# A change to a kernel

A Trainium2 kernel in raw Bass. Each change is traced through the code before it is run; then its result is given, and at the end why.

## The inputs

The reference program's inputs, by name, type and shape:

~~~text
x: float32 [16, 128, 128]
cond_256: float32 [16, 32]
fside_BxS_0: float32 [16, 128]
L0_cond_norm_w: float32 [128, 32]
L0_cond_up_w: float32 [1024, 128]
L0_cond_down_w: float32 [128, 512]
L1_cond_W_t1: float32 [128, 32]
L1_cond_b_t1: float32 [128]
L1_cond_W_t2: float32 [128, 128]
L1_cond_b_t2: float32 [128]
L1_cond_W_c: float32 [768, 128]
L1_cond_b_c: float32 [768]
L1_cond_W_qkv: float32 [384, 128]
L1_cond_b_qkv: float32 [384]
L1_cond_W_o: float32 [128, 128]
L1_cond_b_o: float32 [128]
L1_cond_W_f1: float32 [512, 128]
L1_cond_b_f1: float32 [512]
L1_cond_W_f2: float32 [128, 512]
L1_cond_b_f2: float32 [128]
L2_cond_weight: float32 [128]
L2_cond_bias: float32 [128]
L2_cond_lin_w: float32 [128, 32]
L2_cond_lin_b: float32 [128]
L3_cond_Wd: float32 [128, 128]
L3_cond_bd: float32 [128]
L3_cond_Wu: float32 [128, 128]
L3_cond_bu: float32 [128]
L3_cond_Wdd: float32 [16384, 32]
L3_cond_bdd: float32 [16384]
L3_cond_Wdu: float32 [16384, 32]
L3_cond_bdu: float32 [16384]
~~~

## The kernel

This version passes the check below. Parts that the changes do not touch are left out, as marked.

~~~python
from contextlib import ExitStack
import concourse.bass as bass
from concourse import mybir
ALU = mybir.AluOpType
ACT = mybir.ActivationFunctionType
F32 = mybir.dt.float32
BF16 = mybir.dt.bfloat16
F16 = mybir.dt.float16
AX_X = mybir.AxisListType.X
B = 16
P = 128
D = 128
FF = 512
NF = FF // D
CD = 32
NH = 16
DH = D // NH
GROUP = 4
FAST = (6, 2)
WIDE = (4, 4)
ROW = 64
NCH = NH // 2
NPROD = 6
NROW = NPROD * DH
NROWM = NROW + 3
HB = NH // 2
VW = DH + 2
VN = 128
VPAD = -(-VN // VW) - 1
QD = 32 // 8
ROUND16 = 1536.0
ROUND32 = 12582912.0
SM_SCALE = float(DH) ** -0.5
UP, QKV, WO, WF1, WF2 = 0, 1024, 1408, 1536, 2048
WC, WT2, WD, WU, BDD, BDU, VEC = 2560, 3328, 3456, 3584, 3712, 3840, 3968
NW = 4096
DW_BANK = (3, 4, 5, 6, 3, 4, 1, 2)
STAT_PARTS = (slice(0, 12), slice(12, B))
R_FSIDE, R_BT1, R_BT2, R_BC, R_BO, R_BF1, R_BF2, R_L2W, R_L2B, R_LINB, R_BD, NVEC = (
    0, 16, 17, 18, 24, 25, 29, 30, 31, 32, 33, 34)
G1, B1, G2, B2, A1, A2 = range(6)
def build_program(nc, t_in, out):
    ctx = ExitStack()
    with ctx:
        def sb(name, shape, dt=F32):
            return ctx.enter_context(nc.sbuf_tensor(name, shape, dt))
        def sem(name):
            return ctx.enter_context(nc.semaphore(name))
        bank = [ctx.enter_context(nc.psum_tensor(f"bank{i}", [P, 512], F32)) for i in range(3)]
        s_banks = ctx.enter_context(nc.psum_tensor("s_banks", [P, 2, 512], F32))
        st_banks = ctx.enter_context(nc.psum_tensor("st_banks", [P, 2, 512], F32))
        bank7 = ctx.enter_context(nc.psum_tensor("bank7", [P, 512], F32))
        bk = [bank[0][:, :], bank[1][:, :], bank[2][:, :], s_banks[:, 0, :], s_banks[:, 1, :],
              st_banks[:, 0, :], st_banks[:, 1, :], bank7[:, :]]
# ... lines 55 to 80 left out
        bfa2 = sb("bfa2", [P, B])
        w2 = sb("w2", [P, 1])
        c2 = sb("c2", [P, 2, B])
        bqkv = sb("bqkv", [P, 3 * D])
        bu_row = sb("bu_row", [P, D])
# ... lines 86 to 89 left out
        hl_blocks = sb("hl_blocks", [P, 4, B])
        wd_b = sb("wd_b", [P, B, D])
        wu_b = sb("wu_b", [P, B, D])
        wd_base = sb("wd_base", [P, D])
        wu_base = sb("wu_base", [P, D])
        x = sb("x", [P, B, D])
        x1 = sb("x1", [P, B, D])
# ... lines 97 to 139 left out
        xn3 = sb("xn3", [P, 2, D])
        outT = sb("outT", [P, 2, D])
        wd_now = sb("wd_now", [P, 2, D])
        wu_now = sb("wu_now", [P, 2, D])
        dT = sb("dT", [P, D])
        stack32 = stack[:, :, :, :, :].bitcast(F32)
        names = """ld_up ld_down ld_w ld_vec ld_cond ld_wdd ld_wdu ld_bias out_written ident_ready const_ready
            ident16_ready natT_done upT_ready wts_ready vecT_ready small_done small_ready dsum_ready dtot_done
            wmean_ready wround_ready down16_ready downT_done downT_ready vec1_done scale0_ready z1_ready th1_ready
            s1_ready vec2_done z2_ready th2_ready s2_ready cvec_done cvec_ready aux_ready c2_ready wddt_ready
            hl_ready dw_done dw_ready base_ready ssq_ready ms_ready rinv_ready
            h0_ready hTp_done hT_ready u_done gate_ready hid_ready amax_ready s127_ready qs_ready osc_ready
            hq_ready hqTp_done hqT_ready y_done x1_ready bn1_ready agg_ready var_ready rstd1_ready shift_ready
# ... lines 153 to 155 left out
            xn2_ready h2Tp_done h2T_ready f1_done g2_ready f2_done fT_ready f3_done x3_ready bn3_ready
            mv3_ready ve3_ready rstd3_ready xn3_ready xn3T_done outT_ready wnow_ready dn_done dT_ready up_done
            fin_ready pool_began stack_ready""".split()
        s = {n: sem(n) for n in names}
        s_x = [sem(f"ld_x{g}") for g in range(B // GROUP)]
        def upto(eng, name, n):
            if not isinstance(n, int) or n > 0:
                eng.wait_ge(s[name], n)
        def pipeline(eng, step, lag, first, unroll):
            for t in range(first):
                step(t, t)
            with eng.Fori(0, (B - first) // unroll) as turn:
                for i in range(unroll):
                    step(turn * unroll + (first + i), first + i)
            for t in range(B, B + lag):
                step(t, t)
        def on(t, lo, lag):
            return lo >= lag and not (isinstance(t, int) and t - lag >= B)
        def counted(t):
            return min(t + 1, B) if isinstance(t, int) else t + 1
        def col(ap, t):
            return ap[:, t] if isinstance(t, int) else ap[:, bass.ds(t, 1)]
        def tile(ap, t):
            return ap[:, t, :] if isinstance(t, int) else ap[:, bass.ds(t, 1), :].rearrange("p o d -> p (o d)")
        def pcol(ap, t):
            return ap[:, t:t + 1] if isinstance(t, int) else ap[:, bass.ds(t, 1)]
        def vec(r, n=1):
            return wt[:, VEC + r:VEC + r + n]
        block = ctx.enter_context(nc.Block())
        @block.sync
        def _(sp):
            def rows(a):
                return a.rearrange("(r p) d -> p r d", p=P)
            def nat3(c0, n):
                return nat[:, c0:c0 + n * D].rearrange("p (r d) -> p r d", d=D)
            x_v = t_in["x"].rearrange("b p d -> p b d")
            sp.dma_start(x[:, 0:GROUP, :], x_v[:, 0:GROUP, :]).then_inc(s_x[0], 16)
            sp.dma_start(nat3(UP, 8), rows(t_in["L0_cond_up_w"])).then_inc(s["ld_up"], 16)
            sp.dma_start(down_nat[:, :], t_in["L0_cond_down_w"]).then_inc(s["ld_down"], 16)
            for g in range(1, B // GROUP):
                sp.dma_start(x[:, GROUP * g:GROUP * (g + 1), :], x_v[:, GROUP * g:GROUP * (g + 1), :]).then_inc(s_x[g], 16)
            sp.dma_start(nat3(QKV, 3), rows(t_in["L1_cond_W_qkv"])).then_inc(s["ld_w"], 16)
            sp.dma_start(nat[:, WO:WO + D], t_in["L1_cond_W_o"]).then_inc(s["ld_w"], 16)
            sp.dma_start(nat3(WF1, 4), rows(t_in["L1_cond_W_f1"])).then_inc(s["ld_w"], 16)
            sp.dma_start(nat[:, WF2:WF2 + FF], t_in["L1_cond_W_f2"]).then_inc(s["ld_w"], 16)
            sp.dma_start(nat3(WC, 6), rows(t_in["L1_cond_W_c"])).then_inc(s["ld_w"], 16)
            sp.dma_start(nat[:, WT2:WT2 + D], t_in["L1_cond_W_t2"]).then_inc(s["ld_w"], 16)
            sp.dma_start(nat[:, WD:WD + D], t_in["L3_cond_Wd"]).then_inc(s["ld_w"], 16)
            sp.dma_start(wdd_nat[:, :], t_in["L3_cond_Wdd"].rearrange("(n d) h -> n (d h)", d=D)).then_inc(s["ld_wdd"], 16)
            vrow = nat[:, VEC:VEC + D]
            sp.dma_start(vrow[R_FSIDE:R_FSIDE + B, :], t_in["fside_BxS_0"]).then_inc(s["ld_vec"], 16)
            for r, n, name in ((R_BT1, 1, "L1_cond_b_t1"), (R_BT2, 1, "L1_cond_b_t2"), (R_BC, 6, "L1_cond_b_c"),
                               (R_BO, 1, "L1_cond_b_o"), (R_BF1, 4, "L1_cond_b_f1"), (R_BF2, 1, "L1_cond_b_f2"),
                               (R_L2W, 1, "L2_cond_weight"), (R_L2B, 1, "L2_cond_bias"), (R_LINB, 1, "L2_cond_lin_b"),
                               (R_BD, 1, "L3_cond_bd")):
                sp.dma_start(vrow[r:r + n, :], t_in[name].rearrange("(n d) -> n d", d=D)).then_inc(s["ld_vec"], 16)
            sp.dma_start(nat[:, WU:WU + D], t_in["L3_cond_Wu"]).then_inc(s["ld_vec"], 16)
            sp.dma_start(nat[:, BDD:BDD + D], t_in["L3_cond_bdd"].rearrange("(n d) -> n d", d=D)).then_inc(s["ld_vec"], 16)
            sp.dma_start(nat[:, BDU:BDU + D], t_in["L3_cond_bdu"].rearrange("(n d) -> n d", d=D)).then_inc(s["ld_vec"], 16)
            sp.dma_start(bqkv[:, :], t_in["L1_cond_b_qkv"].rearrange("(o n) -> o n", o=1).broadcast_to([P, 3 * D])
                         ).then_inc(s["ld_bias"], 16)
            sp.dma_start(bu_row[:, :], t_in["L3_cond_bu"].rearrange("(o n) -> o n", o=1).broadcast_to([P, D])
                         ).then_inc(s["ld_bias"], 16)
            sp.dma_start(wdu_nat[:, :], t_in["L3_cond_Wdu"].rearrange("(n d) h -> n (d h)", d=D)).then_inc(s["ld_wdu"], 16)
            out_v = out.rearrange("b p d -> p b d")
            for g in range(B // GROUP):
                sp.wait_ge(s["fin_ready"], GROUP * (g + 1))
                sp.dma_start(out_v[:, 4 * g:4 * g + 4, :], x[:, 4 * g:4 * g + 4, :]).then_inc(s["out_written"], 16)
            sp.wait_ge(s["out_written"], 16 * (B // GROUP))
        @block.gpsimd
        def _(pool):
# ... lines 227 to 241 left out
            def quantise(t, lo):
                if on(t, lo, 2):
                    u = t - 2
                    i = (lo - 2) % 2
                    upto(pool, "hqTp_done", u - 1)
                    pool.wait_ge(s["qs_ready"], u + 1)
                    pool.sem_inc(s["pool_began"], 1)
                    pool.tensor_scalar(hq[:, i, :], hid[:, i, :], qs[:, i:i + 1], ROUND16, ALU.mult, ALU.add
                                       ).then_inc(s["hq_ready"], 1)
            pipeline(pool, quantise, 2, *FAST)
            for n, c in enumerate(STAT_PARTS):
                pool.wait_ge(s["var_ready"], n + 1)
                pool.tensor_tensor(rstd[:, c], vtmp[:, 4, c], neghalf[:, c], ALU.pow).then_inc(s["rstd1_ready"], 1)
                pool.wait_ge(s["rstd1_ready"], n + 1)
                pool.tensor_tensor(shift[:, c], negmean[:, c], rstd[:, c], ALU.mult).then_inc(s["shift_ready"], 1)
            def duplicate(t, lo):
                if on(t, lo, 0):
                    i = lo % 4
                    pool.wait_ge(s["split_ready"], t + 1)
                    pool.sem_inc(s["pool_began"], 1)
                    q, k = stack32[:, i, 0], stack32[:, i, 1]
                    w = DH // 2
                    def at(a, n):
                        return a[:, :, n * w:(n + 1) * w]
                    def twice(a, n):
                        return at(a, n).unsqueeze(2).broadcast_to([P, NH, 2, w])
                    pool.tensor_copy(q[:, :, 3 * w:7 * w].rearrange("p h (r c) -> p h r c", r=2)[:, :, :, 0:w], twice(q, 0))
                    pool.tensor_copy(at(q, 1), at(q, 4))
                    pool.tensor_copy(k[:, :, w:3 * w].rearrange("p h (r c) -> p h r c", r=2), twice(k, 0))
                    pool.tensor_copy(at(k, 3), at(k, 4)).then_inc(s["dup_ready"], 1)
            pipeline(pool, duplicate, 0, *WIDE)
            for n, c in enumerate(STAT_PARTS):
                pool.wait_ge(s["var2_ready"], n + 1)
                pool.tensor_tensor(rstd[:, c], vtmp[:, 4, c], neghalf[:, c], ALU.pow).then_inc(s["rstd2_ready"], 1)
            def adapter(t, lo):
                if on(t, lo, 2):
                    i = (lo - 2) % 2
                    u = t - 2
                    pool.wait_ge(s["ve3_ready"], u + 1)
                    pool.tensor_tensor(rstd3[:, i:i + 1], ve3[:, i:i + 1], neghalf[:, 0:1], ALU.pow
                                       ).then_inc(s["rstd3_ready"], 1)
                if on(t, lo, 4):
                    i = (lo - 4) % 2
                    u = t - 4
                    pool.wait_ge(s["dw_ready"], 8)
                    pool.wait_ge(s["base_ready"], 2)
                    if lo - 4 >= 2:
                        pool.wait_ge(s["up_done"], u - 1)
                    pool.tensor_tensor(wd_now[:, i, :], tile(wd_b, u), wd_base[:, :], ALU.add).then_inc(s["wnow_ready"], 1)
                    pool.tensor_tensor(wu_now[:, i, :], tile(wu_b, u), wu_base[:, :], ALU.add).then_inc(s["wnow_ready"], 1)
            pipeline(pool, adapter, 4, *FAST)
        @block.tensor
        def _(pe):
            pe.wait_ge(s["ident_ready"], 1)
            def turn(b, c0, n=4, rows=P):
                for j in range(n):
                    mm = pe.transpose(bk[b][:, j * D:j * D + rows], nat[0:rows, c0 + j * D:c0 + (j + 1) * D],
                                      ident[0:rows, 0:rows])
                mm.then_inc(s["natT_done"], 1)
            pe.wait_ge(s["ld_cond"], 16 * 4)
            pe.transpose(bk[3][:, 0:B], cond4[:, :, :].rearrange("b q h -> b (q h)"), ident[0:B, 0:B])
            for j, w in enumerate((wt1_nat, normw_nat, linw_nat)):
                mm = pe.transpose(bk[3][0:CD, (j + 1) * D:(j + 2) * D], w[:, :], ident[:, :])
            mm.then_inc(s["small_done"], 1)
            pe.wait_ge(s["ld_up"], 16)
            turn(0, 0)
            turn(1, 512)
            pe.wait_ge(s["small_ready"], 2)
            for j in (1, 0, 2):
                mm = pe.matmul(bk[4][:, j * B:(j + 1) * B], small[:, j, :], condT[0:CD, :], start=True, stop=True)
            mm.then_inc(s["vec1_done"], 1)
            pe.wait_ge(s["dsum_ready"], 1)
            pe.wait_ge(s["const_ready"], 3)
            pe.matmul(bk[2][:, 0:1], ones[:, :], wmean[:, 0:1], start=True, stop=True).then_inc(s["dtot_done"], 1)
            pe.wait_ge(s["ld_w"], 16 * 7)
            turn(6, 1024)
            turn(7, 1536)
# ... lines 319 to 332 left out
            def mlp_a(t, lo):
# ... lines 334 to 371 left out
                if isinstance(t, int) and t == B + 3:
# ... lines 373 to 377 left out
                    mm.then_inc(s["cvec_done"], 1)
            pipeline(pe, mlp_a, 5, *FAST)
            pe.wait_ge(s["hid_ready"], B)
            pe.wait_ge(s["x1_ready"], B)
# ... lines 382 to 387 left out
            def adapter_weights(n):
                w, k = (wdd_t, wdu_t)[n // 4], n % 4
                for j in range(8):
                    mm = pe.matmul(bk[DW_BANK[n]][:, j * 64:(j + 1) * 64],
                                   w[:, :].rearrange("p (a l) -> p l a", l=32)[:, 8 * k + j, :], blocks,
                                   start=True, stop=True)
                mm.then_inc(s["dw_done"], 1)
            def heads(hf):
                for c in range(4):
                    for j in range(2):
                        yield j, c, 4 * hf + c
            def values(u, slot, hf):
                pe.wait_ge(s["probs_ready"], 2 * u + hf + 1)
                v = vaug[:, slot, :, :].rearrange("p h w -> p (h w)")
                for j, c, ch in heads(hf):
                    w = slice((2 * ch + j) * VW, (2 * ch + j) * VW + VN)
                    mm = pe.matmul(bk[7][:, w], probs[:, hf, j, c, :], v[:, w], start=True, stop=True)
                mm.then_inc(s["pv_done"], 1)
            def rows_of(j, n):
                return slice(ROW * j, ROW * j + n)
            def stacked(b, i, which, done):
                for c in range(NCH):
                    mm = pe.transpose(bkb[b][:, c * P:(c + 1) * P],
                                      stack[:, i, which, 2 * c:2 * c + 2, :].rearrange("p h r -> p (h r)"), identb[:, :])
                mm.then_inc(s[done], 1)
            def plain_scores(u, i, hf):
                upto(pe, "max_ready", 2 * u + hf)
                for j, c, ch in heads(hf):
                    r = rows_of(j, NROW)
                    mm = pe.matmul(s_banks[:, j, c * P:(c + 1) * P], qst[r, ch, :], kst[r, i, ch, :],
                                   start=True, stop=True)
                mm.then_inc(s["s_done"], 1)
            def turned_scores(u, i, hf):
                upto(pe, "probs_ready", 2 * u + hf)
                for j, c, ch in heads(hf):
                    r = rows_of(j, NROWM)
                    mm = pe.matmul(st_banks[:, j, c * P:(c + 1) * P], kst[r, i, ch, :], qst2[r, ch, :],
                                   start=True, stop=True)
                mm.then_inc(s["st_done"], 1)
            def attend(t, lo):
# ... lines 428 to 466 left out
                if on(t, lo, 2):
                    if lo == 2:
                        pe.wait_ge(s["dw_ready"], 2)
                    pe.wait_ge(s["kst_ready"], a + 1)
                    pe.wait_ge(s["qst_ready"], a + 1)
# ... lines 472 to 475 left out
                    pe.wait_ge(s["q2_ready"], B)
                    adapter_weights(7)
                if on(t, lo, 4):
                    pe.wait_ge(s["oT_ready"], c + 1)
                    pe.matmul(bk[0][:, 0:P], wt[:, WO:WO + D], oT[:, :], start=True, stop=True).then_inc(s["yp_done"], 1)
                if on(t, lo, 3):
                    if lo == 3:
                        pe.wait_ge(s["dw_ready"], 4)
                    pe.wait_ge(s["q2_ready"], b + 1)
                    turned_scores(b, (lo - 3) % 2, 0)
                if on(t, lo, 4):
                    pe.wait_ge(s["yT_ready"], c + 1)
                    pe.transpose(bk[0][:, 0:P], yT[:, :], ident[:, :]).then_inc(s["y2_done"], 1)
                if on(t, lo, 2):
                    plain_scores(a, (lo - 2) % 2, 1)
                if lo < 2:
                    adapter_weights(2 * lo + 1)
                if on(t, lo, 3):
                    turned_scores(b, (lo - 3) % 2, 1)
                    upto(pe, "o_ready", b)
                    values(b, (lo - 3) % 4, 0)
            pipeline(pe, attend, 4, *WIDE)
            pe.wait_ge(s["probs_ready"], 2 * B)
            pe.wait_ge(s["x2_ready"], B + 1)
            pe.wait_ge(s["dw_ready"], 8)
            def mlp_c(t, lo):
                if on(t, lo, 2):
                    u, i = t - 2, (lo - 2) % 2
                    pe.wait_ge(s["g2_ready"], u + 1)
                    upto(pe, "fT_ready", u)
                    for c in range(NF):
                        mm = pe.matmul(bk[3][:, 0:P], wt[:, WF2 + c * D:WF2 + (c + 1) * D], g2T[:, i, c * P:(c + 1) * P],
                                       start=(c == 0), stop=(c == NF - 1))
                    mm.then_inc(s["f2_done"], 1)
                if on(t, lo, 5):
                    u, i = t - 5, (lo - 5) % 2
                    pe.wait_ge(s["outT_ready"], u + 1)
                    pe.wait_ge(s["wnow_ready"], 2 * u + 2)
                    pe.matmul(bk[6][:, 0:P], wd_now[:, i, :], outT[:, i, :], start=True, stop=True).then_inc(s["dn_done"], 1)
                if on(t, lo, 0):
                    pe.wait_ge(s["xn2_ready"], t + 1)
                    upto(pe, "h2T_ready", t)
                    pe.transpose(bk[0][:, 0:P], xn[:, :], ident[:, :]).then_inc(s["h2Tp_done"], 1)
                if on(t, lo, 1):
                    u, i = t - 1, (lo - 1) % 2
                    pe.wait_ge(s["h2T_ready"], u + 1)
                    if lo - 1 >= 2:
                        pe.wait_ge(s["g2_ready"], u - 1)
                    for c in range(NF):
                        mm = pe.matmul(bk[1 + i][:, c * P:(c + 1) * P], wt[:, WF1 + c * D:WF1 + (c + 1) * D], h2T[:, i, :],
                                       start=True, stop=True)
                    mm.then_inc(s["f1_done"], 1)
                if on(t, lo, 2):
                    u = t - 2
                    pe.wait_ge(s["fT_ready"], u + 1)
                    upto(pe, "x3_ready", u)
                    pe.transpose(bk[4][:, 0:P], fT[:, :], ident[:, :]).then_inc(s["f3_done"], 1)
                if on(t, lo, 4):
                    u, i = t - 4, (lo - 4) % 2
                    pe.wait_ge(s["xn3_ready"], u + 1)
                    upto(pe, "outT_ready", u)
                    pe.transpose(bk[5][:, 0:P], xn3[:, i, :], ident[:, :]).then_inc(s["xn3T_done"], 1)
                if on(t, lo, 5):
                    u, i = t - 5, (lo - 5) % 2
                    pe.wait_ge(s["dT_ready"], u + 1)
                    upto(pe, "fin_ready", u)
                    pe.matmul(bk[7][:, 0:D], dT[:, :], wu_now[:, i, :], start=True, stop=False)
                    pe.matmul(bk[7][:, 0:D], outT[:, i, :], ident[:, :], start=False, stop=True).then_inc(s["up_done"], 1)
            pipeline(pe, mlp_c, 5, *FAST)
        @block.scalar
        def _(act):
            act.dma_start(cond4[:, :, :], t_in["cond_256"].unsqueeze(1).broadcast_to([B, 4, CD])).then_inc(s["ld_cond"], 16)
            act.dma_start(normw_nat[:, :], t_in["L0_cond_norm_w"]).then_inc(s["ld_cond"], 16)
            act.dma_start(wt1_nat[:, :], t_in["L1_cond_W_t1"]).then_inc(s["ld_cond"], 16)
            act.dma_start(linw_nat[:, :], t_in["L2_cond_lin_w"]).then_inc(s["ld_cond"], 16)
            act.wait_ge(s["natT_done"], 2)
            act.copy(wt[:, 512:1024], bk[1]).then_inc(s["upT_ready"], 1)
            act.wait_ge(s["natT_done"], 4)
            act.copy(wt[:, 1536:2048], bk[7]).then_inc(s["wts_ready"], 1)
            act.wait_ge(s["natT_done"], 5)
            act.copy(wt[:, 2048:2560], bk[3]).then_inc(s["wts_ready"], 1)
            act.wait_ge(s["downT_done"], 1)
            act.copy(down_wT[:, :, :].rearrange("p c d -> p (c d)"), bk16[5][:, 0:FF]).then_inc(s["downT_ready"], 1)
            act.wait_ge(s["natT_done"], 6)
            act.copy(wt[:, 2560:3072], bk[2]).then_inc(s["wts_ready"], 1)
            act.wait_ge(s["scale0_ready"], 1)
            def mlp_a(t, lo):
                if on(t, lo, 0):
                    act.wait_ge(s["rinv_ready"], t // GROUP + 1 if isinstance(t, int) else B // GROUP)
                    if lo >= 2:
                        act.wait_ge(s["hTp_done"], t - 1)
                    act.activation(h0[:, lo % 2, :], tile(x, t), ACT.Copy, scale=pcol(rinv, t)).then_inc(s["h0_ready"], 1)
                if on(t, lo, 2):
                    i = (lo - 2) % 2
                    act.wait_ge(s["u_done"], t - 2 + 1)
                    act.activation(gate[:, i, :], bk[3 + i], ACT.Gelu).then_inc(s["gate_ready"], 1)
                if on(t, lo, 0):
                    act.wait_ge(s["hTp_done"], t + 1)
                    act.activation(hT[:, lo % 2, :], bk[0][:, 0:P], ACT.Copy, scale=pcol(scale0, t)).then_inc(s["hT_ready"], 1)
                if on(t, lo, 4):
                    i = (lo - 4) % 2
                    act.wait_ge(s["hqTp_done"], t - 4 + 1)
                    act.activation(hqT[:, i, :], bk16[5][:, 0:FF], ACT.Copy, bias=-ROUND16).then_inc(s["hqT_ready"], 1)
                if isinstance(t, int) and t == B:
                    act.wait_ge(s["natT_done"], 9)
                    act.copy(wt[:, VEC:VEC + NVEC], bk[7][:, 384:384 + NVEC]).then_inc(s["vecT_ready"], 1)
                    act.copy(wt[:, 3584:3968], bk[7][:, 0:384]).then_inc(s["vecT_ready"], 1)
                if isinstance(t, int) and t == B + 1:
                    act.wait_ge(s["z1_ready"], 3)
                    act.wait_ge(s["vecT_ready"], 1)
                    act.activation(z1[:, 1, :], z1[:, 0, :], ACT.Tanh, scale=0.5).then_inc(s["th1_ready"], 1)
                    act.activation(tanb[:, :], z2[:, 1, :], ACT.Tanh, bias=vec(R_LINB)).then_inc(s["th1_ready"], 1)
                if isinstance(t, int) and t == B + 2:
                    act.wait_ge(s["z2_ready"], 1)
                    act.activation(z2[:, 1, :], z2[:, 0, :], ACT.Tanh, scale=0.5).then_inc(s["th2_ready"], 1)
            pipeline(act, mlp_a, 4, *FAST)
            def adapter_out(n):
                act.wait_ge(s["dw_done"], n + 1)
                dst = (wd_b, wu_b)[n // 4][:, :, :].rearrange("p b (q l) -> p l q b", q=4)
                k = n % 4
                act.copy(dst[:, 8 * k:8 * k + 8, :, :], bk[DW_BANK[n]].rearrange("p (l q b) -> p l q b", l=8, q=4)
                         ).then_inc(s["dw_ready"], 1)
            def attend(t, lo):
                b, c = t - 3, t - 4
                if on(t, lo, 0):
# ... lines 601 to 604 left out
                    upto(act, "h1Tp_done", t)
                    act.activation(xn[:, :], tile(x1, t), ACT.Identity, bias=pcol(shift, t), scale=pcol(rstd, t)
                                   ).then_inc(s["xn_ready"], 1)
                if on(t, lo, 2):
                    act.wait_ge(s["qp_done"], t - 2 + 1)
                    act.copy(qst[:, :, :].rearrange("p c k -> p (c k)"), bkb[1]).then_inc(s["qst_ready"], 1)
                if on(t, lo, 0):
                    act.wait_ge(s["h1Tp_done"], t + 1)
                    act.activation(h1T[:, :], bk[0][:, 0:P], ACT.Identity, bias=pcol(cvec[:, B1, :], t),
                                   scale=pcol(cvec[:, G1, :], t)).then_inc(s["h1T_ready"], 1)
                def exps(hf):
                    act.wait_ge(s["st_done"], 2 * b + hf + 1)
                    upto(act, "pv_done", 2 * b + hf - 1)
                    act.activation(probs[:, hf].rearrange("p j c q -> p j (c q)"), st_banks[:, :, :], ACT.Exp,
                                   scale=SM_SCALE).then_inc(s["probs_ready"], 1)
                if on(t, lo, 4):
                    act.wait_ge(s["op_done"], c + 1)
                    act.copy(oT[:, :], bk[0][:, 0:P]).then_inc(s["oT_ready"], 1)
                    act.wait_ge(s["yp_done"], c + 1)
                    act.activation(yT[:, :], bk[0][:, 0:P], ACT.Identity, bias=pcol(boa1, c),
                                   scale=pcol(cvec[:, A1, :], c)).then_inc(s["yT_ready"], 1)
                if on(t, lo, 3):
                    exps(0)
                if on(t, lo, 3):
                    exps(1)
                for n in {0: (0,), 1: (1, 2), 2: (3,), B + 2: (4, 5), B + 3: (6, 7)}.get(t if isinstance(t, int) else None, ()):
                    adapter_out(n)
            pipeline(act, attend, 4, *WIDE)
            def mlp_c(t, lo):
                if on(t, lo, 2):
                    u = t - 2
                    act.wait_ge(s["f2_done"], u + 1)
                    act.activation(fT[:, :], bk[3][:, 0:P], ACT.Identity, bias=pcol(bfa2, u),
                                   scale=pcol(cvec[:, A2, :], u)).then_inc(s["fT_ready"], 1)
                if on(t, lo, 5):
                    u = t - 5
                    act.wait_ge(s["dn_done"], u + 1)
                    act.activation(dT[:, :], bk[6][:, 0:P], ACT.Relu, bias=vec(R_BD)).then_inc(s["dT_ready"], 1)
                if on(t, lo, 0):
                    act.wait_ge(s["h2Tp_done"], t + 1)
                    act.activation(h2T[:, lo % 2, :], bk[0][:, 0:P], ACT.Identity, bias=pcol(cvec[:, B2, :], t),
                                   scale=pcol(cvec[:, G2, :], t)).then_inc(s["h2T_ready"], 1)
                if on(t, lo, 1):
                    u, i = t - 1, (lo - 1) % 2
                    act.wait_ge(s["f1_done"], u + 1)
                    if lo - 1 >= 2:
                        act.wait_ge(s["f2_done"], u - 1)
                    for c in range(NF):
                        a = act.activation(g2T[:, i, c * P:(c + 1) * P], bk[1 + i][:, c * P:(c + 1) * P],
                                           ACT.Gelu_apprx_tanh, bias=vec(R_BF1 + c))
                    a.then_inc(s["g2_ready"], 1)
                if on(t, lo, 4):
                    u, i = t - 4, (lo - 4) % 2
                    act.wait_ge(s["xn3T_done"], u + 1)
                    act.activation(outT[:, i, :], bk[5][:, 0:P], ACT.Identity, bias=pcol(c2[:, 1, :], u), scale=w2[:, :]
                                   ).then_inc(s["outT_ready"], 1)
            pipeline(act, mlp_c, 5, *FAST)
        @block.vector
        def _(dve):
            dve.sem_inc(s["x2_ready"], 1)
            def squares(g):
                c = slice(GROUP * g, GROUP * (g + 1))
                dve.wait_ge(s_x[g], 16)
                dve.tensor_tensor(x1[:, c, :], x[:, c, :], x[:, c, :], ALU.mult).then_inc(s["ssq_ready"], 1)
                dve.wait_ge(s["ssq_ready"], 2 * g + 1)
                dve.tensor_reduce(ssq[:, 0, c], x1[:, c, :], AX_X, ALU.add).then_inc(s["ssq_ready"], 1)
                dve.wait_ge(s["ssq_ready"], 2 * g + 2)
                dve.tensor_scalar(ssq[:, 1, c], ssq[:, 0, c], 1.0 / D, 1e-6, ALU.mult, ALU.add).then_inc(s["ms_ready"], 1)
            dve.wait_ge(s["ident_ready"], 1)
            dve.tensor_copy(ident16[:, :], ident[:, :]).then_inc(s["ident16_ready"], 1)
            dve.tensor_copy(identb[:, :], ident[:, :]).then_inc(s["ident16_ready"], 1)
            squares(0)
            dve.wait_ge(s["ld_down"], 16)
            dve.tensor_reduce(wmean[:, 0:1], down_nat[:, :], AX_X, ALU.add, apply_absolute_value=True
                              ).then_inc(s["dsum_ready"], 1)
            dve.wait_ge(s["small_done"], 1)
            dve.tensor_copy(condT[:, :], bk[3][:, 0:B]).then_inc(s["small_ready"], 1)
            dve.tensor_copy(small[:, :, :].rearrange("p a d -> p (a d)"), bk[3][0:CD, D:4 * D]).then_inc(s["small_ready"], 1)
            dve.wait_ge(s["natT_done"], 1)
            dve.tensor_copy(wt[:, 0:512], bk[0]).then_inc(s["upT_ready"], 1)
            dve.wait_ge(s["vec1_done"], 1)
            dve.tensor_scalar(scale0[:, :], bk[4][:, B:2 * B], 1.0, None, ALU.add).then_inc(s["scale0_ready"], 1)
            dve.tensor_copy(z1[:, 2, :], bk[4][:, 0:B])
            dve.tensor_copy(z2[:, 1, :], bk[4][:, 2 * B:3 * B]).then_inc(s["z1_ready"], 1)
# ... lines 689 to 694 left out
            dve.wait_ge(s["wround_ready"], 1)
            dve.tensor_scalar(down_q[:, :], down_nat[:, :], wmean[:, 2:3], ROUND32, ALU.mult, ALU.add
                              ).then_inc(s["wround_ready"], 1)
            dve.wait_ge(s["wround_ready"], 2)
            dve.tensor_scalar(down_nat[:, :], down_q[:, :], -ROUND32, 1.0, ALU.add, ALU.min).then_inc(s["wround_ready"], 1)
            dve.wait_ge(s["wround_ready"], 3)
            dve.tensor_scalar(down_t16[:, :], down_nat[:, :], -1.0, None, ALU.max).then_inc(s["down16_ready"], 1)
# ... lines 702 to 714 left out
            def aggregate(n, agg, var):
                c = STAT_PARTS[n]
                me, mo = bnst[:, c, 1], bnst[:, c, 4]
                dve.tensor_tensor(vtmp[:, 0, c], me, mo, ALU.add)
                dve.tensor_tensor(vtmp[:, 1, c], me, mo, ALU.subtract)
                dve.tensor_tensor(vtmp[:, 2, c], bnst[:, c, 2], bnst[:, c, 5], ALU.add).then_inc(s[agg], 1)
                dve.wait_ge(s[agg], 2 * n + 1)
                dve.tensor_scalar(negmean[:, c], vtmp[:, 0, c], -0.5, None, ALU.mult)
                dve.tensor_tensor(vtmp[:, 3, c], vtmp[:, 1, c], vtmp[:, 1, c], ALU.mult)
                dve.tensor_scalar(vtmp[:, 5, c], vtmp[:, 2, c], 1.0 / D, 1e-5, ALU.mult, ALU.add).then_inc(s[agg], 1)
                dve.wait_ge(s[agg], 2 * n + 2)
                dve.scalar_tensor_tensor(out=vtmp[:, 4, c], in0=vtmp[:, 3, c], scalar=0.25, in1=vtmp[:, 5, c],
                                         op0=ALU.mult, op1=ALU.add).then_inc(s[var], 1)
            def mlp_a(t, lo):
                if isinstance(t, int) and t == B + 1:
# ... lines 730 to 737 left out
                if on(t, lo, 5):
                    u = t - 5
                    dve.wait_ge(s["y_done"], u + 1)
                    dve.scalar_tensor_tensor(out=tile(x1, u), in0=bk[6][:, 0:D], scalar=pcol(osc, u), in1=tile(x, u),
                                             op0=ALU.mult, op1=ALU.add).then_inc(s["x1_ready"], 1)
                if on(t, lo, 2):
                    u, i = t - 2, (lo - 2) % 2
# ... lines 745 to 747 left out
                if on(t, lo, 5):
                    u = t - 5
                    dve.wait_ge(s["x1_ready"], u + 1)
                    dve.bn_stats(tile(bnst, u), tile(x1, u)).then_inc(s["bn1_ready"], 1)
                if on(t, lo, 2):
                    u, i = t - 2, (lo - 2) % 2
# ... lines 754 to 757 left out
                    dve.reciprocal(qs[:, i:i + 1], s127[:, i:i + 1]).then_inc(s["qs_ready"], 1)
                    dve.tensor_scalar(pcol(osc, u), s127[:, i:i + 1], wmean[:, 1:2], None, ALU.mult
                                      ).then_inc(s["osc_ready"], 1)
                if isinstance(t, int) and t == B:
                    dve.wait_ge(s["vecT_ready"], 1)
                    dve.tensor_scalar(z1[:, 0, :], z1[:, 2, :], vec(R_BT1), None, ALU.add).then_inc(s["z1_ready"], 1)
                    dve.tensor_scalar(w2[:, :], vec(R_L2W), vec(R_L2W), None, ALU.mult).then_inc(s["z1_ready"], 1)
                if isinstance(t, int) and t == B + 1:
                    dve.wait_ge(s["th1_ready"], 2)
                    dve.scalar_tensor_tensor(out=z1[:, 2, :], in0=z1[:, 1, :], scalar=1.0, in1=z1[:, 0, :],
                                             op0=ALU.add, op1=ALU.mult).then_inc(s["th1_ready"], 1)
                    dve.tensor_scalar(c2[:, 0, :], tanb[:, :], vec(R_L2B), vec(R_L2W), ALU.add, ALU.mult
                                      ).then_inc(s["c2_ready"], 1)
                    dve.wait_ge(s["th1_ready"], 3)
                    dve.tensor_scalar(z1[:, 2, :], z1[:, 2, :], 0.5, None, ALU.mult).then_inc(s["s1_ready"], 1)
                    dve.wait_ge(s["c2_ready"], 1)
                    dve.tensor_scalar(c2[:, 1, :], c2[:, 0, :], vec(R_L2B), None, ALU.add).then_inc(s["c2_ready"], 1)
                if isinstance(t, int) and t == B + 2:
                    dve.wait_ge(s["vec2_done"], 1)
                    dve.scalar_tensor_tensor(out=z2[:, 0, :], in0=bk[0][:, 0:B], scalar=vec(R_BT2), in1=vec(R_FSIDE, B),
                                             op0=ALU.add, op1=ALU.add).then_inc(s["z2_ready"], 1)
                    dve.wait_ge(s["th2_ready"], 1)
                    dve.scalar_tensor_tensor(out=z2[:, 2, :], in0=z2[:, 1, :], scalar=1.0, in1=z2[:, 0, :],
                                             op0=ALU.add, op1=ALU.mult).then_inc(s["th2_ready"], 1)
                    dve.wait_ge(s["th2_ready"], 2)
                    dve.tensor_scalar(z2[:, 2, :], z2[:, 2, :], 0.5, None, ALU.mult).then_inc(s["s2_ready"], 1)
                if isinstance(t, int) and t == B + 3:
                    dve.wait_ge(s["cvec_done"], 1)
                    dve.tensor_tensor(cvec[:, :, :], bk[7][:, 0:6 * B].rearrange("p (j b) -> p j b", b=B),
                                      vec(R_BC, 6).unsqueeze(2).broadcast_to([P, 6, B]), ALU.add
                                      ).then_inc(s["cvec_ready"], 1)
                    dve.wait_ge(s["vecT_ready"], 2)
                    dve.scalar_tensor_tensor(out=wd_base[:, :], in0=wt[:, BDD:BDD + D], scalar=0.1, in1=wt[:, WD:WD + D],
                                             op0=ALU.mult, op1=ALU.add).then_inc(s["base_ready"], 1)
                    dve.scalar_tensor_tensor(out=wu_base[:, :], in0=wt[:, BDU:BDU + D], scalar=0.1, in1=wt[:, WU:WU + D],
                                             op0=ALU.mult, op1=ALU.add).then_inc(s["base_ready"], 1)
                if isinstance(t, int) and t == B + 4:
                    dve.wait_ge(s["cvec_ready"], 1)
                    dve.tensor_scalar(boa1[:, :], cvec[:, A1, :], vec(R_BO), None, ALU.mult).then_inc(s["aux_ready"], 1)
                    dve.tensor_scalar(bfa2[:, :], cvec[:, A2, :], vec(R_BF2), None, ALU.mult).then_inc(s["aux_ready"], 1)
            pipeline(dve, mlp_a, 5, *FAST)
            dve.wait_ge(s["bn1_ready"], B)
            aggregate(1, "agg_ready", "var_ready")
            dve.wait_ge(s["ld_bias"], 32)
            def attend(t, lo):
# ... lines 803 to 819 left out
                if on(t, lo, 0):
                    dve.wait_ge(s["qkv_done"], t + 1)
                    dve.tensor_tensor(qk[:, :, :].rearrange("p a d -> p (a d)"), bk[1][:, 0:2 * D], bqkv[:, 0:2 * D],
                                      ALU.add).then_inc(s["qk_ready"], 1)
                    dve.tensor_tensor(vaug[:, lo % 4, 0:NH, 0:DH], bk[1][:, 2 * D:3 * D].rearrange("p (h d) -> p h d", d=DH),
                                      bqkv[:, 2 * D:3 * D].rearrange("p (h d) -> p h d", d=DH), ALU.add
                                      ).then_inc(s["qk_ready"], 1)
                def maxima(hf):
                    dve.wait_ge(s["s_done"], 2 * a + hf + 1)
                    o = nmax[:, HB * hf:HB * (hf + 1)].rearrange("p (c j) -> p j c", j=2)
                    dve.tensor_reduce(o, s_banks[:, :, :].rearrange("p j (c k) -> p j c k", k=P), AX_X, ALU.max,
                                      negate=True).then_inc(s["max_ready"], 1)
                if on(t, lo, 2):
                    maxima(0)
                if on(t, lo, 4):
                    dve.wait_ge(s["y2_done"], c + 1)
                    dve.tensor_tensor(tile(x2, c), bk[0][:, 0:D], tile(x1, c), ALU.add).then_inc(s["x2_ready"], 1)
                if on(t, lo, 0):
                    i = lo % 4
# ... lines 839 to 857 left out
                if on(t, lo, 4):
                    dve.wait_ge(s["x2_ready"], c + 2)
                    dve.bn_stats(tile(bnst, c), tile(x2, c)).then_inc(s["bn2_ready"], 1)
                if on(t, lo, 2):
                    dve.wait_ge(s["max_ready"], 2 * a + 2)
                    m = [stack[:, (lo - 2) % 4, 0, :, NROW + n] for n in range(3)]
                    dve.tensor_copy(m[0], nmax[:, :]).then_inc(s["max_part"], 1)
                    dve.wait_ge(s["max_part"], 3 * a + 1)
                    dve.tensor_tensor(nmr[:, :], nmax[:, :], m[0], ALU.subtract).then_inc(s["max_part"], 1)
                    dve.wait_ge(s["max_part"], 3 * a + 2)
                    dve.tensor_copy(m[1], nmr[:, :]).then_inc(s["max_part"], 1)
                    dve.wait_ge(s["max_part"], 3 * a + 3)
                    dve.tensor_tensor(m[2], nmr[:, :], m[1], ALU.subtract).then_inc(s["m_ready"], 1)
                if isinstance(t, int) and t == B:
                    dve.wait_ge(s["ld_wdu"], 16)
                    dve.wait_ge(s["wddt_ready"], 1)
                    dve.transpose(wdu_t[:, 0:D * CD // 2], wdu_nat[:, 0:D * CD // 2])
                if isinstance(t, int) and t == B + 1:
                    dve.transpose(wdu_t[:, D * CD // 2:], wdu_nat[:, D * CD // 2:]).then_inc(s["wddt_ready"], 1)
            pipeline(dve, attend, 4, *WIDE)
            dve.wait_ge(s["bn2_ready"], B)
            aggregate(1, "agg2_ready", "var2_ready")
            dve.wait_ge(s["rstd2_ready"], 1)
            def mlp_c(t, lo):
                if on(t, lo, 0):
                    upto(dve, "h2Tp_done", t)
                    if isinstance(t, int) is False or t >= STAT_PARTS[0].stop:
                        dve.wait_ge(s["rstd2_ready"], 2)
                    dve.tensor_scalar(xn[:, :], tile(x2, t), pcol(negmean, t), pcol(rstd, t), ALU.add, ALU.mult
                                      ).then_inc(s["xn2_ready"], 1)
                if on(t, lo, 3):
                    u, i = t - 3, (lo - 3) % 2
                    upto(dve, "xn3T_done", u - 1)
                    dve.wait_ge(s["rstd3_ready"], u + 1)
                    dve.tensor_scalar(xn3[:, i, :], x3[:, i, :], mv3[:, i, 0:1], rstd3[:, i:i + 1], ALU.subtract, ALU.mult
                                      ).then_inc(s["xn3_ready"], 1)
                if on(t, lo, 2):
                    u, i = t - 2, (lo - 2) % 2
                    dve.wait_ge(s["f3_done"], u + 1)
                    dve.tensor_tensor(x3[:, i, :], bk[4][:, 0:D], tile(x2, u), ALU.add).then_inc(s["x3_ready"], 1)
                    dve.wait_ge(s["x3_ready"], u + 1)
                    dve.bn_stats(st3[:, i, :], x3[:, i, :]).then_inc(s["bn3_ready"], 1)
                    dve.wait_ge(s["rstd2_ready"], 1)
                    dve.wait_ge(s["bn3_ready"], u + 1)
                    dve.bn_aggr(mv3[:, i, :], st3[:, i, :]).then_inc(s["mv3_ready"], 1)
                    dve.wait_ge(s["mv3_ready"], u + 1)
                    dve.tensor_scalar(ve3[:, i:i + 1], mv3[:, i, 1:2], 1e-5, None, ALU.add).then_inc(s["ve3_ready"], 1)
                if on(t, lo, 5):
                    u = t - 5
                    dve.wait_ge(s["up_done"], u + 1)
                    dve.tensor_tensor(tile(x, u), bk[7][:, 0:D], bu_row[:, :], ALU.add).then_inc(s["fin_ready"], 1)
            pipeline(dve, mlp_c, 5, *FAST)
_INS = ['x', 'cond_256', 'fside_BxS_0', 'L0_cond_norm_w', 'L0_cond_up_w', 'L0_cond_down_w', 'L1_cond_W_t1',
        'L1_cond_b_t1', 'L1_cond_W_t2', 'L1_cond_b_t2', 'L1_cond_W_c', 'L1_cond_b_c', 'L1_cond_W_qkv',
        'L1_cond_b_qkv', 'L1_cond_W_o', 'L1_cond_b_o', 'L1_cond_W_f1', 'L1_cond_b_f1', 'L1_cond_W_f2',
        'L1_cond_b_f2', 'L2_cond_weight', 'L2_cond_bias', 'L2_cond_lin_w', 'L2_cond_lin_b', 'L3_cond_Wd',
        'L3_cond_bd', 'L3_cond_Wu', 'L3_cond_bu', 'L3_cond_Wdd', 'L3_cond_bdd', 'L3_cond_Wdu', 'L3_cond_bdu']
def kernel(**inputs):
    import numpy as _np
    import concourse.bacc as _bacc
    from concourse import mybir as _mybir
    from concourse.bass_utils import run_bass_kernel_spmd as _run
    nc = _bacc.Bacc("TRN2", target_bir_lowering=False, num_devices=1)
    arrays, args = {}, {}
    for name in _INS:
        a = _np.ascontiguousarray(inputs[name])
        arrays[f"in_{name}_dram"] = a
        args[name] = nc.dram_tensor(f"in_{name}_dram", a.shape, _mybir.dt.from_np(a.dtype), kind="ExternalInput").ap()
    out = nc.dram_tensor("out_dram", (B, P, D), _mybir.dt.float32, kind="ExternalOutput").ap()
    build_program(nc, args, out)
    r = _run(nc, [arrays], core_ids=[0])
    return r.results[0]["out_dram"]
~~~

## The check

Each version is built for the chip and then run in the instruction-level simulator with its race detector on. The run must end, and the outputs must be finite and agree with the reference within bounds. A version can fail by a data race, a semaphore race, a deadlock, NaN or inf, wrong values, a read of memory that it has not written, or a refusal by the build. The simulator fills memory that was never written with NaN and refuses most reads of bytes that still belong to an earlier tile. The race detector takes semaphore waits and drains, with what follows from them, as order. Queue order serves between TensorE's matmuls and transposes, except in the row-tile case below; on another engine it does not order a compute instruction's write after an earlier compute instruction's read, whatever the distance. It also counts as data races, when nothing orders them, two engines on one PSUM bank and 32-partition quadrant, reads included; two matmuls from different row tiles of one tiling mode into one bank and quadrant; and two Pool instructions in which different Q7 cores both read or both write the same 16 partitions, the cores being counted from each operand's start partition. A wait on an engine's compute instruction covers its earlier compute instructions. Most reads of SBUF or PSUM bytes last written under another tensor's name are refused, padding included.

## Change 1, to the kernel above

~~~diff
--- before.py
+++ after.py
@@ -17,6 +17,7 @@
 DH = D // NH
 GROUP = 4
 FAST = (6, 2)
+DEEP = (8, 2)
 WIDE = (4, 4)
 ROW = 64
 NCH = NH // 2
@@ -274,22 +275,22 @@
                 pool.wait_ge(s["var2_ready"], n + 1)
                 pool.tensor_tensor(rstd[:, c], vtmp[:, 4, c], neghalf[:, c], ALU.pow).then_inc(s["rstd2_ready"], 1)
             def adapter(t, lo):
-                if on(t, lo, 2):
-                    i = (lo - 2) % 2
-                    u = t - 2
+                if on(t, lo, 5):
+                    i = (lo - 5) % 2
+                    u = t - 5
+                    pool.wait_ge(s["dw_ready"], 8)
+                    pool.wait_ge(s["base_ready"], 2)
+                    if lo - 5 >= 2:
+                        pool.wait_ge(s["up_done"], u - 1)
+                    pool.tensor_tensor(wd_now[:, i, :], tile(wd_b, u), wd_base[:, :], ALU.add).then_inc(s["wnow_ready"], 1)
+                    pool.tensor_tensor(wu_now[:, i, :], tile(wu_b, u), wu_base[:, :], ALU.add).then_inc(s["wnow_ready"], 1)
+                if on(t, lo, 3):
+                    i = (lo - 3) % 2
+                    u = t - 3
                     pool.wait_ge(s["ve3_ready"], u + 1)
                     pool.tensor_tensor(rstd3[:, i:i + 1], ve3[:, i:i + 1], neghalf[:, 0:1], ALU.pow
                                        ).then_inc(s["rstd3_ready"], 1)
-                if on(t, lo, 4):
-                    i = (lo - 4) % 2
-                    u = t - 4
-                    pool.wait_ge(s["dw_ready"], 8)
-                    pool.wait_ge(s["base_ready"], 2)
-                    if lo - 4 >= 2:
-                        pool.wait_ge(s["up_done"], u - 1)
-                    pool.tensor_tensor(wd_now[:, i, :], tile(wd_b, u), wd_base[:, :], ALU.add).then_inc(s["wnow_ready"], 1)
-                    pool.tensor_tensor(wu_now[:, i, :], tile(wu_b, u), wu_base[:, :], ALU.add).then_inc(s["wnow_ready"], 1)
-            pipeline(pool, adapter, 4, *FAST)
+            pipeline(pool, adapter, 5, *DEEP)
         @block.tensor
         def _(pe):
             pe.wait_ge(s["ident_ready"], 1)
@@ -499,16 +500,16 @@
             pe.wait_ge(s["x2_ready"], B + 1)
             pe.wait_ge(s["dw_ready"], 8)
             def mlp_c(t, lo):
-                if on(t, lo, 2):
-                    u, i = t - 2, (lo - 2) % 2
+                if on(t, lo, 3):
+                    u, i = t - 3, (lo - 3) % 2
                     pe.wait_ge(s["g2_ready"], u + 1)
                     upto(pe, "fT_ready", u)
                     for c in range(NF):
                         mm = pe.matmul(bk[3][:, 0:P], wt[:, WF2 + c * D:WF2 + (c + 1) * D], g2T[:, i, c * P:(c + 1) * P],
                                        start=(c == 0), stop=(c == NF - 1))
                     mm.then_inc(s["f2_done"], 1)
-                if on(t, lo, 5):
-                    u, i = t - 5, (lo - 5) % 2
+                if on(t, lo, 6):
+                    u, i = t - 6, (lo - 6) % 2
                     pe.wait_ge(s["outT_ready"], u + 1)
                     pe.wait_ge(s["wnow_ready"], 2 * u + 2)
                     pe.matmul(bk[6][:, 0:P], wd_now[:, i, :], outT[:, i, :], start=True, stop=True).then_inc(s["dn_done"], 1)
@@ -525,23 +526,23 @@
                         mm = pe.matmul(bk[1 + i][:, c * P:(c + 1) * P], wt[:, WF1 + c * D:WF1 + (c + 1) * D], h2T[:, i, :],
                                        start=True, stop=True)
                     mm.then_inc(s["f1_done"], 1)
-                if on(t, lo, 2):
-                    u = t - 2
+                if on(t, lo, 3):
+                    u = t - 3
                     pe.wait_ge(s["fT_ready"], u + 1)
                     upto(pe, "x3_ready", u)
                     pe.transpose(bk[4][:, 0:P], fT[:, :], ident[:, :]).then_inc(s["f3_done"], 1)
-                if on(t, lo, 4):
-                    u, i = t - 4, (lo - 4) % 2
+                if on(t, lo, 5):
+                    u, i = t - 5, (lo - 5) % 2
                     pe.wait_ge(s["xn3_ready"], u + 1)
                     upto(pe, "outT_ready", u)
                     pe.transpose(bk[5][:, 0:P], xn3[:, i, :], ident[:, :]).then_inc(s["xn3T_done"], 1)
-                if on(t, lo, 5):
-                    u, i = t - 5, (lo - 5) % 2
+                if on(t, lo, 6):
+                    u, i = t - 6, (lo - 6) % 2
                     pe.wait_ge(s["dT_ready"], u + 1)
                     upto(pe, "fin_ready", u)
                     pe.matmul(bk[7][:, 0:D], dT[:, :], wu_now[:, i, :], start=True, stop=False)
                     pe.matmul(bk[7][:, 0:D], outT[:, i, :], ident[:, :], start=False, stop=True).then_inc(s["up_done"], 1)
-            pipeline(pe, mlp_c, 5, *FAST)
+            pipeline(pe, mlp_c, 6, *DEEP)
         @block.scalar
         def _(act):
             act.dma_start(cond4[:, :, :], t_in["cond_256"].unsqueeze(1).broadcast_to([B, 4, CD])).then_inc(s["ld_cond"], 16)
@@ -631,19 +632,24 @@
                     adapter_out(n)
             pipeline(act, attend, 4, *WIDE)
             def mlp_c(t, lo):
-                if on(t, lo, 2):
-                    u = t - 2
+                if on(t, lo, 3):
+                    u = t - 3
                     act.wait_ge(s["f2_done"], u + 1)
                     act.activation(fT[:, :], bk[3][:, 0:P], ACT.Identity, bias=pcol(bfa2, u),
                                    scale=pcol(cvec[:, A2, :], u)).then_inc(s["fT_ready"], 1)
-                if on(t, lo, 5):
-                    u = t - 5
+                if on(t, lo, 6):
+                    u = t - 6
                     act.wait_ge(s["dn_done"], u + 1)
                     act.activation(dT[:, :], bk[6][:, 0:P], ACT.Relu, bias=vec(R_BD)).then_inc(s["dT_ready"], 1)
                 if on(t, lo, 0):
                     act.wait_ge(s["h2Tp_done"], t + 1)
                     act.activation(h2T[:, lo % 2, :], bk[0][:, 0:P], ACT.Identity, bias=pcol(cvec[:, B2, :], t),
                                    scale=pcol(cvec[:, G2, :], t)).then_inc(s["h2T_ready"], 1)
+                if on(t, lo, 5):
+                    u, i = t - 5, (lo - 5) % 2
+                    act.wait_ge(s["xn3T_done"], u + 1)
+                    act.activation(outT[:, i, :], bk[5][:, 0:P], ACT.Identity, bias=pcol(c2[:, 1, :], u), scale=w2[:, :]
+                                   ).then_inc(s["outT_ready"], 1)
                 if on(t, lo, 1):
                     u, i = t - 1, (lo - 1) % 2
                     act.wait_ge(s["f1_done"], u + 1)
@@ -653,12 +659,7 @@
                         a = act.activation(g2T[:, i, c * P:(c + 1) * P], bk[1 + i][:, c * P:(c + 1) * P],
                                            ACT.Gelu_apprx_tanh, bias=vec(R_BF1 + c))
                     a.then_inc(s["g2_ready"], 1)
-                if on(t, lo, 4):
-                    u, i = t - 4, (lo - 4) % 2
-                    act.wait_ge(s["xn3T_done"], u + 1)
-                    act.activation(outT[:, i, :], bk[5][:, 0:P], ACT.Identity, bias=pcol(c2[:, 1, :], u), scale=w2[:, :]
-                                   ).then_inc(s["outT_ready"], 1)
-            pipeline(act, mlp_c, 5, *FAST)
+            pipeline(act, mlp_c, 6, *DEEP)
         @block.vector
         def _(dve):
             dve.sem_inc(s["x2_ready"], 1)
@@ -885,14 +886,14 @@
                         dve.wait_ge(s["rstd2_ready"], 2)
                     dve.tensor_scalar(xn[:, :], tile(x2, t), pcol(negmean, t), pcol(rstd, t), ALU.add, ALU.mult
                                       ).then_inc(s["xn2_ready"], 1)
-                if on(t, lo, 3):
-                    u, i = t - 3, (lo - 3) % 2
+                if on(t, lo, 4):
+                    u, i = t - 4, (lo - 4) % 2
                     upto(dve, "xn3T_done", u - 1)
                     dve.wait_ge(s["rstd3_ready"], u + 1)
                     dve.tensor_scalar(xn3[:, i, :], x3[:, i, :], mv3[:, i, 0:1], rstd3[:, i:i + 1], ALU.subtract, ALU.mult
                                       ).then_inc(s["xn3_ready"], 1)
-                if on(t, lo, 2):
-                    u, i = t - 2, (lo - 2) % 2
+                if on(t, lo, 3):
+                    u, i = t - 3, (lo - 3) % 2
                     dve.wait_ge(s["f3_done"], u + 1)
                     dve.tensor_tensor(x3[:, i, :], bk[4][:, 0:D], tile(x2, u), ALU.add).then_inc(s["x3_ready"], 1)
                     dve.wait_ge(s["x3_ready"], u + 1)
@@ -902,11 +903,11 @@
                     dve.bn_aggr(mv3[:, i, :], st3[:, i, :]).then_inc(s["mv3_ready"], 1)
                     dve.wait_ge(s["mv3_ready"], u + 1)
                     dve.tensor_scalar(ve3[:, i:i + 1], mv3[:, i, 1:2], 1e-5, None, ALU.add).then_inc(s["ve3_ready"], 1)
-                if on(t, lo, 5):
-                    u = t - 5
+                if on(t, lo, 6):
+                    u = t - 6
                     dve.wait_ge(s["up_done"], u + 1)
                     dve.tensor_tensor(tile(x, u), bk[7][:, 0:D], bu_row[:, :], ALU.add).then_inc(s["fin_ready"], 1)
-            pipeline(dve, mlp_c, 5, *FAST)
+            pipeline(dve, mlp_c, 6, *DEEP)
 _INS = ['x', 'cond_256', 'fside_BxS_0', 'L0_cond_norm_w', 'L0_cond_up_w', 'L0_cond_down_w', 'L1_cond_W_t1',
         'L1_cond_b_t1', 'L1_cond_W_t2', 'L1_cond_b_t2', 'L1_cond_W_c', 'L1_cond_b_c', 'L1_cond_W_qkv',
         'L1_cond_b_qkv', 'L1_cond_W_o', 'L1_cond_b_o', 'L1_cond_W_f1', 'L1_cond_b_f1', 'L1_cond_W_f2',
~~~

### Trace

1. Hunks in order.
- `DEEP = (8, 2)`: 8 peeled steps, unroll 2.
- Pool `adapter`: the `wd_now`/`wu_now` stage goes from lag 4 to 5 and in front; `rstd3` goes from lag 2 to 3; total lag 5.
- PE `mlp_c`: f2 (bank 3) and f3 (bank 4) go to lag 3, xn3T (bank 5) to 5, dn (bank 6) and up (bank 7) to 6. h2Tp (bank 0) and f1 (banks 1, 2) stay.
- ACT `mlp_c`: fT to lag 3, dT to 6, `outT` to 5 and in front of the Gelu stage.
- DVE `mlp_c`: `xn3` to lag 4, `x3`/`st3`/`mv3`/`ve3` to 3, fin to 6.
- No buffer is added.

2. Trip counts. `pipeline` with first 8, unroll 2 gives (16-8)//2 = 4 turns, t = 8..15, with lo 8 or 9. The tail runs t = 16..21 for lag 6 and 16..20 for Pool. The last up is u = 15 at t = 21; the last wnow is u = 15 at t = 20, bringing `wnow_ready` to 32, which is `2 * u + 2` at u = 15. Slots: lo and t share parity, so at t = 10 (lo = 8), `(lo - 5) % 2` is 1 and u = 5. Guards such as `if lo - 5 >= 2` are taken at lo = 8 (3 >= 2), so every loop trip has its wait. In the peeled part, lo = 5, 6 give u = 0, 1 without the wait, and lo = 7 gives u = 2 with `up_done` >= 1. The counts agree.

3. Can the new depths form a cycle? PE step t in order:
- f2(t-3) needs g2(t-3) from ACT step t-2 and fT(t-4) from ACT t-1.
- dn(t-6) needs outT(t-6) from ACT t-1 and wnow(t-6) from Pool t-1.
- h2Tp(t) needs xn(t), first in DVE step t, which waits h2Tp(t-1).
- f1(t-1) needs h2T(t-1) and g2(t-3).
- f3(t-3) needs fT(t-3), first in ACT step t, which needs only the f2 just issued.
- xn3T(t-5) needs xn3(t-5) from DVE t-1.
- up(t-6) needs dT(t-6), second in ACT step t, after the dn already issued.

4. ACT step t is fT, dT, h2T, outT, g2. The moved `outT` waits `xn3T_done` for t-5, so g2(t-1) now queues behind it. Does PE need g2(t-1) to reach xn3T(t-5)? No: f1(t-1) uses `g2_ready` >= t-2, meaning g2(t-3). The dependence runs one way. g2(t-1) waits `f2_done` >= t-2, meaning f2(t-3), at the head of PE step t.

5. Pool step t: wnow(t-5) waits `up_done` >= t-6, meaning up(t-7) in PE step t-1; then rstd3(t-3) waits ve3(t-3) in DVE step t. Swapping them puts rstd3(t-3) behind an up. Who consumes it? DVE xn3(t-3) at step t+1, feeding PE step t+2. The up it stands behind is in PE step t-1, which needs Pool's wnow(t-7) from step t-2. At t = 10, wnow(5) waits up(3) in PE step 9, and rstd3(7) feeds DVE step 11. Everything points backward. At t = 5 `dw_ready` >= 8 and `base_ready` >= 2 come from earlier phases; PE already waits for the former before `mlp_c`.

6. DVE order is xn(t), xn3(t-4), x3..ve3(t-3), fin(t-6). f3(t-3) is in PE step t and needs x3(t-4) from DVE t-1; fin(t-6) needs up(t-6) in PE step t. No DVE item asks for a later step.

7. Slot reuse with two copies, each needing a semaphore path:
- `rstd3` slot at u: Pool waits `ve3_ready` >= u+1. ve3(u) is in DVE step u+3, after xn3(u-2) in step u+2. Covered.
- `ve3` slot at u: before it in the same step xn3(u-1) waits `rstd3_ready` >= u, covering Pool's read of u-2.
- `x3`, `mv3` at u: xn3(u-2) reads them in DVE step u+2. Queue order alone would not do on this engine, but the same step goes on to `dve.wait_ge(s["mv3_ready"], u + 1)` for unit u-1, an instruction issued after xn3(u-2). Covered.
- `xn3` at u: `upto(dve, "xn3T_done", u - 1)` covers PE's read of u-2.
- `wd_now`, `wu_now` at u: `up_done` >= u-1 covers up(u-2), and dn(u-2) before it.
- `outT` at u: xn3T(u) is in PE step u+5, behind up(u-2) in step u+4; the wait on `xn3T_done` >= u+1 covers that read.
- `g2T` at u: `f2_done` >= u-1 covers f2(u-2).

8. Single buffers. `fT` at u waits f2(u) in PE step u+3, after f3(u-1) in step u+2. `dT` at u waits dn(u) in step u+6, after up(u-1) in step u+5. `xn` waits `h2Tp_done` >= t. `h2T` at t waits h2Tp(t), behind f1(t-2) in step t-1. All are ordered by PE position plus a wait.

9. PSUM: the Trainium skill's PSUM page says two engines in one bank and quadrant must be kept apart. Bank 3: f2(u) waits `fT_ready` >= u. Bank 4: `x3_ready` >= u. Bank 5: `outT_ready` >= u. Bank 7: `fin_ready` >= u. Bank 6 has no `dT_ready` wait on dn itself; is ACT's read of dn(u-1) finished? up(u-1), one PE step earlier, waited `dT_ready` >= u, so yes. Banks 1 and 2: f1(u) waits `g2_ready` >= u-1, freeing u-2's bank. The bank-3 and bank-7 accumulation groups each stay whole, with `start` on the first matmul.

10. Peeled t = 6, 7 now use an integer t, so `dve.wait_ge(s["rstd2_ready"], 2)` is skipped for two more columns. Those are columns 6 and 7, inside `slice(0, 12)`, already covered by `dve.wait_ge(s["rstd2_ready"], 1)`; Pool's possible write is to columns 12..15, other bytes. From t = 8 the second wait applies.

11. Entry from `attend`, partly left out: the opening PE waits are untouched, and every moved stage starts later, so no first write comes sooner. `outT` moves a step later too, with `c2` and `w2` long since written. Each changed semaphore keeps one incrementing engine.

12. Forecast: a pass. The riskiest access is ACT's write of `outT` over the copy that up(u-2) reads, closed by `act.wait_ge(s["xn3T_done"], u + 1)` with xn3T(u) behind up(u-2) on PE. The riskiest wait is Pool's `up_done` before `rstd3`, which always looks one PE step back.

Verdict before the run: it passes the check (chance of passing: 94 in 100).

### Result

The version passed the check.

## Why change 1 passed

A near version failed with a data race:

~~~text
RaceCondition: Single-core race (core 0)
WRITE(wu_now) without proper synchronization with prior op READ(wu_now) which is PE instruction #1592, but this WRITE is only synchronized with PE instructions through #1590.
Prior Instruction I-1656 :  PE Matmult wait:S[fin_ready]>=R[PE_tmp_1588] out=[dt.float32@bank7_set:[[512, 128], [1, 128]]] in=[dt.float32@wu_now_set+128:[[256, 128], [1, 128]], dt.float32@dT_set:[[128, 128], [1, 128]]] start_tensor_calc=True stop_tensor_calc=False tile_size=(128, 128) tile_position=(0, 0) 
[cut]
~~~

From that version to this one:

~~~diff
--- before.py
+++ after.py
@@ -18,4 +18,5 @@
 GROUP = 4
 FAST = (6, 2)
+DEEP = (8, 2)
 WIDE = (4, 4)
 ROW = 64
@@ -290,5 +291,5 @@
                     pool.tensor_tensor(rstd3[:, i:i + 1], ve3[:, i:i + 1], neghalf[:, 0:1], ALU.pow
                                        ).then_inc(s["rstd3_ready"], 1)
-            pipeline(pool, adapter, 5, *FAST)
+            pipeline(pool, adapter, 5, *DEEP)
         @block.tensor
         def _(pe):
@@ -542,5 +543,5 @@
                     pe.matmul(bk[7][:, 0:D], dT[:, :], wu_now[:, i, :], start=True, stop=False)
                     pe.matmul(bk[7][:, 0:D], outT[:, i, :], ident[:, :], start=False, stop=True).then_inc(s["up_done"], 1)
-            pipeline(pe, mlp_c, 6, *FAST)
+            pipeline(pe, mlp_c, 6, *DEEP)
         @block.scalar
         def _(act):
@@ -659,5 +660,5 @@
                                            ACT.Gelu_apprx_tanh, bias=vec(R_BF1 + c))
                     a.then_inc(s["g2_ready"], 1)
-            pipeline(act, mlp_c, 6, *FAST)
+            pipeline(act, mlp_c, 6, *DEEP)
         @block.vector
         def _(dve):
@@ -907,5 +908,5 @@
                     dve.wait_ge(s["up_done"], u + 1)
                     dve.tensor_tensor(tile(x, u), bk[7][:, 0:D], bu_row[:, :], ALU.add).then_inc(s["fin_ready"], 1)
-            pipeline(dve, mlp_c, 6, *FAST)
+            pipeline(dve, mlp_c, 6, *DEEP)
 _INS = ['x', 'cond_256', 'fside_BxS_0', 'L0_cond_norm_w', 'L0_cond_up_w', 'L0_cond_down_w', 'L1_cond_W_t1',
         'L1_cond_b_t1', 'L1_cond_W_t2', 'L1_cond_b_t2', 'L1_cond_W_c', 'L1_cond_b_c', 'L1_cond_W_qkv',
~~~

The easiest break is the guard `if lo - 5 >= 2:` in Pool's `adapter`. It tests the build-time `lo`, so one false value drops the wait from every turn of the loop.

With `DEEP`, the loop's `lo` is 8 or 9. `lo - 5` is then 3 or 4, and each trip carries `pool.wait_ge(s["up_done"], u - 1)`, which covers up(u-2), the last reader of that slot. Among the peeled steps only u = 0 and 1 go without it, and they overwrite nothing.

The near version has the same body under `FAST`, where `lo` is 6 or 7 and `lo - 5` is 1 or 2. Every `lo = 6` trip (t = 8, u = 3; t = 10, u = 5, and so on) writes slot 1 with no `up_done` wait of its own. For u = 3 the newest `up_done` wait, at u = 2, is `up_done` >= 1, which covers up(0) but not up(1).

The message fits: the earlier READ is the first up matmul on `wu_now_set+128`, slot 1, and its register wait on `fin_ready` places it in the loop. The pair is likely up(1) against the write for u = 3.

The deciding rule is in the check and the message: one engine's write needs a semaphore path from another engine's earlier read.

On a chip. No chip run of this version is shown, and a pass in the simulator leaves that open.

The trace in hindsight. Step 2 decided it. It evaluates the guard at "lo = 8 (3 >= 2)" and finds a wait on every loop trip; recounted, 8 and 9 give 3 and 4. Its peeled values also hold: u = 0, 1 unguarded, and u = 2 waiting for `up_done` >= 1.

Step 8 is false where it lists `h2T` under "Single buffers": the code writes `h2T[:, lo % 2, :]`, two slots. The order it gives, behind f1(t-2), is right for the slot's reuse.

The pass settles the cycle questions of steps 3 to 6 and the slot and bank questions of steps 7 to 9 for the simulator. Step 11 notes that `attend` is partly left out; its closure rests on stages only starting later.

To carry over. When a stage's lag grows in a loop whose slot-reuse wait is guarded by a build-time index, evaluate the guard for each index that the loop body uses. With a guard such as `if lo - 5 >= 2:`, the peeled count must reach at least the lag plus the number of slots (5 + 2 here), or some trips lose the wait on every turn.
